# Reordering of work within a slot on all engines, gate and up products issued separately, and the low parts of rotated queries and keys split between GpSimd and VectorE

A Trainium2 kernel in raw Bass, reviewed for correctness before it was run.

## The reference

~~~python
import numpy as np
import jax
import jax.numpy as jnp
def _softmax(x, axis=-1):
    return jax.nn.softmax(x, axis=axis)
def _gelu(x):
    return jax.nn.gelu(x, approximate=True)
def _silu(x):
    return jax.nn.silu(x)
def _sigmoid(x):
    return jax.nn.sigmoid(x)
def _layernorm(x, axis=-1, eps=1e-05):
    m = jnp.mean(x, axis=axis, keepdims=True)
    v = jnp.var(x, axis=axis, keepdims=True)
    return (x - m) / jnp.sqrt(v + eps)
def _scatter_add(tgt, idx, src, axis=0):
    return tgt.at[idx].add(src)
def _segment_sum(src, seg, n):
    return jax.ops.segment_sum(src, seg, n)
kernel_name = 'mk_macaron_d1_jaxref_r4_919c31'
def setup_inputs(seed: int=0):
    np.random.seed(seed)
    _w = jnp.asarray
    def _L0_attn_setup():
        import jax, jax.numpy as jnp
        import numpy as np
        THETA = 10000.0
        def _rope(x, cos, sin):
            xr = x.reshape(*x.shape[:-1], -1, 2)
            x0, x1 = (xr[..., 0], xr[..., 1])
            o0 = x0 * cos - x1 * sin
            o1 = x0 * sin + x1 * cos
            return jnp.stack([o0, o1], axis=-1).reshape(x.shape)
        key = jax.random.key(seed)
        ks = jax.random.split(key, 7)
        B, S, D = (4, 512, 256)
        sd = 1.0 / np.sqrt(D)
        return {'x': jax.random.normal(ks[0], (B, S, D), dtype=jnp.float32), 'wq_w': jax.random.normal(ks[1], (D, D), dtype=jnp.float32) * sd, 'wq_b': jax.random.normal(ks[2], (D,), dtype=jnp.float32) * 0.01, 'wk_w': jax.random.normal(ks[3], (D, D), dtype=jnp.float32) * sd, 'wk_b': jax.random.normal(ks[4], (D,), dtype=jnp.float32) * 0.01, 'wv_w': jax.random.normal(ks[5], (D, D), dtype=jnp.float32) * sd, 'wv_b': jax.random.normal(ks[6], (D,), dtype=jnp.float32) * 0.01}
    _L0_attn_in = _L0_attn_setup()
    def _L0_ffn_setup():
        import jax, jax.numpy as jnp
        import numpy as np
        DIM = 256
        HIDDEN = 768
        SCALE = 1.0 / 127.0
        def _dequant(w_int, dtype):
            return w_int.astype(dtype) * jnp.asarray(SCALE, dtype)
        key = jax.random.key(seed)
        k_x, k_g, k_u, k_d = jax.random.split(key, 4)
        x = jax.random.normal(k_x, (4, 512, DIM), dtype=jnp.float32)
        w_gate = jax.random.randint(k_g, (HIDDEN, DIM), -127, 128, dtype=jnp.int32)
        w_up = jax.random.randint(k_u, (HIDDEN, DIM), -127, 128, dtype=jnp.int32)
        w_down = jax.random.randint(k_d, (DIM, HIDDEN), -127, 128, dtype=jnp.int32)
        return {'x': x, 'w_gate': w_gate, 'w_up': w_up, 'w_down': w_down}
    _L0_ffn_in = _L0_ffn_setup()
    _d = {'L0_attn_x': _L0_attn_in['x'], 'L0_attn_wq_w': _L0_attn_in['wq_w'], 'L0_attn_wq_b': _L0_attn_in['wq_b'], 'L0_attn_wk_w': _L0_attn_in['wk_w'], 'L0_attn_wk_b': _L0_attn_in['wk_b'], 'L0_attn_wv_w': _L0_attn_in['wv_w'], 'L0_attn_wv_b': _L0_attn_in['wv_b'], 'L0_ffn_w_gate': _L0_ffn_in['w_gate'], 'L0_ffn_w_up': _L0_ffn_in['w_up'], 'L0_ffn_w_down': _L0_ffn_in['w_down']}
    _x0 = _d['L0_attn_x']
    _d['L0_attn_x'] = jax.random.normal(jax.random.fold_in(jax.random.key(seed), 1), (16, 512, 256), dtype=_x0.dtype)
    del _x0
    return _d
def reference(L0_attn_x, L0_attn_wq_w, L0_attn_wq_b, L0_attn_wk_w, L0_attn_wk_b, L0_attn_wv_w, L0_attn_wv_b, L0_ffn_w_gate, L0_ffn_w_up, L0_ffn_w_down):
    def _L0_attn_ref(x, wq_w, wq_b, wk_w, wk_b, wv_w, wv_b):
        import jax, jax.numpy as jnp
        import numpy as np
        THETA = 10000.0
        def _rope(x, cos, sin):
            xr = x.reshape(*x.shape[:-1], -1, 2)
            x0, x1 = (xr[..., 0], xr[..., 1])
            o0 = x0 * cos - x1 * sin
            o1 = x0 * sin + x1 * cos
            return jnp.stack([o0, o1], axis=-1).reshape(x.shape)
        B, S, D = x.shape
        q = jnp.einsum('bsd,ed->bse', x, wq_w) + wq_b
        k = jnp.einsum('bsd,ed->bse', x, wk_w) + wk_b
        v = jnp.einsum('bsd,ed->bse', x, wv_w) + wv_b
        inv_freq = 1.0 / THETA ** (jnp.arange(0, D, 2, dtype=jnp.float32) / D)
        ang = jnp.arange(S, dtype=jnp.float32)[:, None] * inv_freq[None, :]
        cos, sin = (jnp.cos(ang), jnp.sin(ang))
        q = _rope(q, cos, sin)
        k = _rope(k, cos, sin)
        scores = jnp.einsum('bqd,bkd->bqk', q, k) / jnp.sqrt(jnp.float32(D))
        probs = jax.nn.softmax(scores.astype(jnp.float32), axis=-1)
        return jnp.einsum('bqk,bkd->bqd', probs, v)
    def _L0_ffn_ref(x, w_gate, w_up, w_down):
        import jax, jax.numpy as jnp
        import numpy as np
        DIM = 256
        HIDDEN = 768
        SCALE = 1.0 / 127.0
        def _dequant(w_int, dtype):
            return w_int.astype(dtype) * jnp.asarray(SCALE, dtype)
        wg = _dequant(w_gate, x.dtype)
        wu = _dequant(w_up, x.dtype)
        wd = _dequant(w_down, x.dtype)
        gate = jnp.einsum('bsd,hd->bsh', x, wg)
        up = jnp.einsum('bsd,hd->bsh', x, wu)
        h = jax.nn.silu(gate) * up
        return jnp.einsum('bsh,dh->bsd', h, wd)
    x = L0_attn_x
    x = x + 0.5 * _L0_ffn_ref(_layernorm(x, axis=-1), L0_ffn_w_gate, L0_ffn_w_up, L0_ffn_w_down)
    x = x + _L0_attn_ref(_layernorm(x, axis=-1), L0_attn_wq_w, L0_attn_wq_b, L0_attn_wk_w, L0_attn_wk_b, L0_attn_wv_w, L0_attn_wv_b)
    x = x + 0.5 * _L0_ffn_ref(_layernorm(x, axis=-1), L0_ffn_w_gate, L0_ffn_w_up, L0_ffn_w_down)
    return x
_drawn_inputs = setup_inputs
def setup_inputs(seed=0):
    import zlib
    import numpy as np
    out = dict(_drawn_inputs(seed))
    spreads = {}
    factors = {'L0_attn_wq_w': 22.76,
     'L0_attn_wq_b': 200.0,
     'L0_attn_wk_w': 22.744,
     'L0_attn_wk_b': 200.0,
     'L0_attn_wv_w': 22.726,
     'L0_attn_wv_b': 200.0}
    for name, (base, spread) in spreads.items():
        noise = np.random.default_rng([zlib.crc32(name.encode()), seed]).standard_normal(out[name].shape)
        drawn = base * np.exp(spread * noise) if base else spread * noise
        out[name] = jnp.asarray(drawn.astype(out[name].dtype))
    for name, factor in factors.items():
        out[name] = (out[name] * factor).astype(out[name].dtype)
    return out
~~~

## The kernel before

This version passed the check below.

~~~python
from contextlib import ExitStack
import numpy as np
import concourse.bass as bass
from concourse import mybir
F32 = mybir.dt.float32
F32R = mybir.dt.float32r
I32 = mybir.dt.int32
ALU = mybir.AluOpType
ACT = mybir.ActivationFunctionType
AX_X = mybir.AxisListType.X
P = 128
BATCHES, TOKENS, D = 16, 512, 256
HIDDEN = 768
TILES = TOKENS // P
DC = D // P
CHUNKS = HIDDEN // P
SLOTS = 2 * CHUNKS
EPS = 1e-5
THETA = 10000.0
WEIGHT_SCALE = 1.0 / 127.0
GATE, UP, DOWN = range(3)
Q, K, V = range(3)
FIRST, ATTEND, SECOND, SECOND_DOWN, AHEAD = "first", "attend", "second", "second_down", "ahead"
LAG = {AHEAD: -1, FIRST: 0, ATTEND: 1, SECOND: 2, SECOND_DOWN: 3}
START, STEADY, STEADY_END, END = -1, 4, 15, BATCHES + 3
ORDER = {
    "chunk": [(s, FIRST if s < CHUNKS else SECOND) for s in range(SLOTS)],
    "norm": [("n3a", SECOND), ("n3b", SECOND), ("n1a", AHEAD), ("n1b", AHEAD), ("n2a", FIRST), ("n2b", FIRST)],
    "turn": [("n2b", ATTEND), ("n3a", SECOND), ("n3b", SECOND), ("n1a", AHEAD), ("p0", ATTEND),
             ("p1", ATTEND), ("n1b", AHEAD), ("p2", ATTEND), ("p3", ATTEND), ("n2a", FIRST)],
    "out": [(f"second{t}", SECOND_DOWN) for t in range(TILES)]
    + [(name, stage) for t in range(TILES) for name, stage in ((f"attend{t}", ATTEND), (f"first{t}", FIRST))],
}
NORM_SLOT = {"n3a": 0, "n3b": 2, "n1a": 4, "n1b": 6, "n2a": 8, "n2b": 10}
def active(stage, i):
    return 0 <= i - LAG[stage] < BATCHES
class Step:
    def __init__(self, i, r=None):
        self.i, self.r = i, r
    def has(self, stage):
        return active(stage, self.i)
    def start(self, kind):
        n = sum(active(stage, j) for j in range(START, self.i) for _, stage in ORDER[kind])
        return n if self.r is None else self.r * len(ORDER[kind]) + n
    def before(self, kind, use):
        names = [name for name, _ in ORDER[kind]]
        return self.start(kind) + sum(active(stage, self.i) for _, stage in ORDER[kind][:names.index(use)])
    def after(self, kind, use):
        stage = dict(ORDER[kind])[use]
        return self.before(kind, use) + active(stage, self.i)
    def norms(self, slot, later=0):
        for name, at in NORM_SLOT.items():
            if (at + later) % SLOTS == slot:
                stage = dict(ORDER["norm"])[name] if at + later < SLOTS else dict(ORDER["turn"])[name]
                if self.has(stage):
                    yield name
    def times(self, stage, per, k):
        n = per * (self.i - LAG[stage]) + k
        return n if self.r is None else self.r * per + n
def reuse(eng, sem, value):
    if not isinstance(value, int) or value > 0:
        eng.wait_ge(sem, value)
def build(nc, x, wq, bq, wk, bk, wv, bv, w_gate, w_up, w_down, rope, out):
    with ExitStack() as ctx:
        def sb(name, shape, dt=F32):
            return ctx.enter_context(nc.sbuf_tensor(name, shape, dt))
        def bank(name):
            return ctx.enter_context(nc.psum_tensor(name, [P, 512], F32))
        def sem(name):
            return ctx.enter_context(nc.semaphore(name))
        ffn_hi, ffn_lo = sb("ffn_hi", [P, 3, DC * HIDDEN], F32R), sb("ffn_lo", [P, 3, DC * HIDDEN], F32R)
        qkv_hi, qkv_lo = sb("qkv_hi", [P, 3, DC * D], F32R), sb("qkv_lo", [P, 3, DC * D], F32R)
        rope_sb = sb("rope_sb", [P, 2, TOKENS])
        ident = sb("ident", [P, P])
        ones = sb("ones", [P, P])
        ones_r = sb("ones_r", [2, P], F32R)
        qk_bias = sb("qk_bias", [P, 2, DC])
        v_bias = sb("v_bias", [2, D])
        v_bias_lo = sb("v_bias_lo", [1, D], F32R)
        v_bias_parts = sb("v_bias_parts", [2, D], F32R)
        minus_half = sb("minus_half", [P, 2])
        lo_squares = sb("lo_squares", [P, 3])
        lo_total = sb("lo_total", [P, 1])
        wide_flag = sb("wide_flag", [1, 1], I32)
        x_in = sb("x_in", [P, TILES, D])
        x_first = sb("x_first", [P, TILES, D])
        mid = sb("mid", [P, 3, TILES, D])
        x_attend, x_norm3, x_second = (mid[:, n] for n in range(3))
        xn = sb("xn", [P, 2, 2, D])
        bn = sb("bn", [P, 2, 2, 6])
        mean_var = sb("mean_var", [P, 2, 2, 2])
        var_eps, minus_mean = sb("var_eps", [P, 2, 2]), sb("minus_mean", [P, 2, 2])
        minus_twice = sb("minus_twice", [P, 2, 2])
        rstd, shift = sb("rstd", [P, 2, 2]), sb("shift", [P, 2, 2])
        xt_hi = {n: sb(f"xt_hi{n}", [P, DC, TOKENS], F32R) for n in (1, 2, 3)}
        xt_lo = {n: sb(f"xt_lo{n}", [P, DC, TOKENS], F32R) for n in (1, 2, 3)}
        gated = sb("gated", [P, 2, TOKENS])
        hid = sb("hid", [P, 3, TOKENS])
        hid_hi = {f: sb(f"hid_hi_{f}", [P, CHUNKS, TOKENS], F32R) for f in (FIRST, SECOND)}
        hid_lo = {f: sb(f"hid_lo_{f}", [P, CHUNKS, TOKENS], F32R) for f in (FIRST, SECOND)}
        turned_qk = sb("turned_qk", [P, 2, DC, TOKENS])
        cross = sb("cross", [P, DC, TOKENS])
        qk_hi, qk_lo = sb("qk_hi", [P, 2, DC, TOKENS], F32R), sb("qk_lo", [P, 2, DC, TOKENS], F32R)
        v_hi, v_lo = sb("v_hi", [P, TILES, D], F32R), sb("v_lo", [P, TILES, D], F32R)
        minus_max, exp_bias = sb("minus_max", [P, TILES]), sb("exp_bias", [P, TILES])
        prob_sum, prob_inv = sb("prob_sum", [P, TILES]), sb("prob_inv", [P, TILES])
        prob = sb("prob", [P, 2, TOKENS])
        pt_hi, pt_lo = sb("pt_hi", [P, TILES, P], F32R), sb("pt_lo", [P, TILES, P], F32R)
        raw = {
            GATE: mid[:].rearrange("p n t d -> p (n t d)")[:, 0:CHUNKS * D],
            UP: mid[:].rearrange("p n t d -> p (n t d)")[:, CHUNKS * D:2 * CHUNKS * D],
            DOWN: turned_qk[:].rearrange("p n c t -> p (n c t)")[:, 0:DC * HIDDEN],
        }
        raw_qkv = {
            Q: cross[:].rearrange("p c t -> p (c t)")[:, 0:DC * D],
            K: cross[:].rearrange("p c t -> p (c t)")[:, DC * D:2 * DC * D],
            V: turned_qk[:].rearrange("p n c t -> p (n c t)")[:, DC * HIDDEN:DC * HIDDEN + DC * D],
        }
        gate_ps, up_ps = [bank("gate_ps0"), bank("gate_ps1")], [bank("up_ps0"), bank("up_ps1")]
        att_ps = [bank("att_ps0"), bank("att_ps1")]
        turn_ps, out_ps = bank("turn_ps"), bank("out_ps")
        setup_ps = [*gate_ps, *up_ps, *att_ps]
        w_loaded = [sem(f"w_loaded{n}") for n in range(6)]
        const_loaded, made, cast, setup_turned, setup_hi, setup_lo = (
            sem(n) for n in ("const_loaded", "made", "cast", "setup_turned", "setup_hi", "setup_lo"))
        bias_split, bias_placed, squared, total_ready, total_copied, flag_ready = (
            sem(n) for n in ("bias_split", "bias_placed", "squared", "total_ready", "total_copied", "flag_ready"))
        x_loaded, x_first_copied, x_second_copied, stored = (
            sem(n) for n in ("x_loaded", "x_first_copied", "x_second_copied", "stored"))
        bn_done, aggregated, spread_ready, rstd_ready, shift_ready, normed = (
            sem(n) for n in ("bn_done", "aggregated", "spread_ready", "rstd_ready", "shift_ready", "normed"))
        twice_ready = sem("twice_ready")
        turned, turned_hi, turned_lo = sem("turned"), sem("turned_hi"), sem("turned_lo")
        gate_ready, up_ready, tanh_ready, silu_ready, hid_ready, hid_hi_ready, hid_lo_ready = (
            sem(n) for n in ("gate_ready", "up_ready", "tanh_ready", "silu_ready", "hid_ready", "hid_hi_ready", "hid_lo_ready"))
        out_ready, out_taken = sem("out_ready"), sem("out_taken")
        qk_ready, qk_taken, rotated, qk_hi_ready, qk_lo_ready = (
            sem(n) for n in ("qk_ready", "qk_taken", "rotated", "qk_hi_ready", "qk_lo_ready"))
        v_ready, v_hi_ready, v_lo_ready = sem("v_ready"), sem("v_hi_ready"), sem("v_lo_ready")
        score_ready, max_ready, bias_ready, exp_ready, inv_ready = (
            sem(n) for n in ("score_ready", "max_ready", "bias_ready", "exp_ready", "inv_ready"))
        gate_blocks = [raw[GATE].rearrange("p (h d) -> p h d", d=D)[:, h, c * P:(c + 1) * P]
                       for c in range(DC) for h in range(CHUNKS)]
        up_blocks = [raw[UP].rearrange("p (h d) -> p h d", d=D)[:, h, c * P:(c + 1) * P]
                     for c in range(DC) for h in range(CHUNKS)]
        down_blocks = [raw[DOWN].rearrange("p (c q h) -> p c h q", c=DC, h=CHUNKS)[:, c, h, :]
                       for h in range(CHUNKS) for c in range(DC)]
        qkv_blocks = {w: [raw_qkv[w].rearrange("p (c d) -> p c d", c=DC)[:, c, dc * P:(dc + 1) * P]
                          for dc in range(DC) for c in range(DC)] for w in (Q, K, V)}
        groups = []
        for n, blocks in ((GATE, gate_blocks), (UP, up_blocks), (DOWN, down_blocks)):
            for g in range(0, len(blocks), 4):
                groups.append((n, blocks[g:g + 4], ffn_hi[:, n, g * P:(g + 4) * P], ffn_lo[:, n, g * P:(g + 4) * P]))
        for w in (Q, K, V):
            groups.append((3 + w, qkv_blocks[w], qkv_hi[:, w, :], qkv_lo[:, w, :]))
        GROUPS = len(groups)
        norm_source = {"n1": x_in, "n2": x_attend, "n3": x_norm3}
        half = {"a": 0, "b": 1}
        def turned_x(parts, name):
            h = half[name[2]]
            return parts[int(name[1])][:, :, h * 2 * P:(h + 1) * 2 * P]
        def chunk_stage(s):
            return FIRST if s < CHUNKS else SECOND
        def run(eng, iteration, steady_end=STEADY_END):
            for i in range(START, STEADY):
                iteration(Step(i))
            with eng.Fori(0, steady_end - STEADY) as r:
                iteration(Step(STEADY, r))
            for i in range(steady_end, END):
                iteration(Step(i))
        block = ctx.enter_context(nc.Block())
        @block.sync
        def _(sp):
            sp.dma_start(raw[GATE].bitcast(I32), w_gate.rearrange("(p h) d -> p (h d)", h=CHUNKS)).then_inc(w_loaded[GATE], 16)
            sp.dma_start(raw[UP].bitcast(I32), w_up.rearrange("(p h) d -> p (h d)", h=CHUNKS)).then_inc(w_loaded[UP], 16)
            sp.dma_start(x_in[:], x[0].rearrange("(p t) d -> p t d", t=TILES)).then_inc(x_loaded, 16)
            sp.dma_start(raw[DOWN].bitcast(I32).rearrange("p (c n) -> p c n", c=DC),
                         w_down.rearrange("(c p) n -> p c n", p=P)).then_inc(w_loaded[DOWN], 16)
            sp.wait_ge(bias_split, 2)
            sp.dma_start(v_bias_parts[1:2, :].bitcast(F32), v_bias_lo[0:1, :].bitcast(F32)).then_inc(bias_placed, 16)
            def batch(s, stage, later=0):
                n = s.i - LAG[stage] + later
                return n if s.r is None else sp.snap(s.r + n)
            def iteration(s):
                if s.has(SECOND_DOWN):
                    finished = out[batch(s, SECOND_DOWN)].rearrange("(p t) d -> p t d", t=TILES)
                    sp.wait_ge(out_taken, s.after("out", "second3"))
                    sp.dma_start(finished, x_second).then_inc(stored, 16)
                if s.has(SECOND):
                    if s.has(SECOND_DOWN):
                        sp.wait_ge(stored, s.times(SECOND_DOWN, 16, 16))
                    else:
                        sp.wait_ge(normed, s.after("norm", "n3b"))
                    sp.dma_start(x_second, x_norm3).then_inc(x_second_copied, 16)
                if s.has(AHEAD):
                    if s.has(FIRST):
                        sp.wait_ge(out_taken, s.after("out", "first3"))
                    else:
                        sp.wait_ge(normed, s.after("norm", "n1b"))
                    sp.dma_start(x_first[:], x_in[:]).then_inc(x_first_copied, 16)
                if active(AHEAD, s.i + 1):
                    coming = x[batch(s, AHEAD, 1)].rearrange("(p t) d -> p t d", t=TILES)
                    sp.wait_ge(x_first_copied, s.times(AHEAD, 16, 16))
                    sp.dma_start(x_in[:], coming).then_inc(x_loaded, 16)
            run(sp, iteration, STEADY_END - 1)
            sp.wait_ge(stored, 16 * BATCHES)
        @block.gpsimd
        def _(pool):
            pool.memset(ident[:], 0.0).then_inc(made, 1)
            pool.memset(ones[:], 1.0).then_inc(made, 1)
            pool.memset(minus_half[:], -0.5).then_inc(made, 1)
            pool.wait_ge(made, 1)
            pool.affine_select(out=ident[:], in_=ident[:], compare_op=ALU.not_equal, fill=1.0,
                               base=0, pattern=[[-1, P]], channel_multiplier=1).then_inc(made, 1)
            def inverse_std(s, name):
                h = half[name[2]]
                n = s.before("norm", name)
                pool.wait_ge(spread_ready, (n + 1) * 2)
                nc.gpsimd.tensor_tensor(rstd[:, h], var_eps[:, h], minus_half[:], ALU.pow).then_inc(rstd_ready, 1)
                pool.wait_ge(rstd_ready, n + 1)
                nc.gpsimd.tensor_tensor(shift[:, h], minus_mean[:, h], rstd[:, h], ALU.mult).then_inc(shift_ready, 1)
            def hidden_lo(s, slot):
                n = s.before("chunk", slot)
                f = chunk_stage(slot)
                pool.wait_ge(hid_hi_ready, n + 1)
                nc.gpsimd.tensor_tensor(hid_lo[f][:, slot % CHUNKS], hid[:, slot % 3],
                                        hid_hi[f][:, slot % CHUNKS].bitcast(F32), ALU.subtract).then_inc(hid_lo_ready, 1)
            def rotate(s, w):
                pool.wait_ge(qk_taken, s.times(ATTEND, 2, w + 1))
                nc.gpsimd.tensor_tensor(turned_qk[:, w, 0], turned_qk[:, w, 0], cross[:, 0], ALU.subtract)
                nc.gpsimd.tensor_tensor(turned_qk[:, w, 1], turned_qk[:, w, 1], cross[:, 1], ALU.add).then_inc(rotated, 1)
            def rotated_lo(s, w):
                pool.wait_ge(qk_hi_ready, s.times(ATTEND, 2, w + 1))
                nc.gpsimd.tensor_tensor(qk_lo[:, w], turned_qk[:, w], qk_hi[:, w].bitcast(F32),
                                        ALU.subtract).then_inc(qk_lo_ready, 1)
            def iteration(s):
                for slot in range(SLOTS):
                    if slot == 2 and s.has(ATTEND):
                        rotated_lo(s, Q)
                    if slot == 3 and s.has(ATTEND):
                        rotated_lo(s, K)
                    if s.has(chunk_stage(slot)):
                        hidden_lo(s, slot)
                    for name in s.norms(slot):
                        inverse_std(s, name)
                    if slot == 1 and s.has(ATTEND):
                        rotate(s, Q)
                    if slot == 2 and s.has(ATTEND):
                        rotate(s, K)
            run(pool, iteration)
        @block.scalar
        def _(act):
            for w, weight in ((Q, wq), (K, wk)):
                act.dma_start(raw_qkv[w], weight.rearrange("(p c) d -> p (c d)", c=DC)).then_inc(w_loaded[3 + w], 16)
            act.dma_start(raw_qkv[V].rearrange("p (c d) -> p c d", c=DC),
                          wv.rearrange("(c p) d -> p c d", p=P)).then_inc(w_loaded[3 + V], 16)
            act.dma_start(rope_sb[:], rope.rearrange("n p t -> p n t")).then_inc(const_loaded, 16)
            for w, bias in ((Q, bq), (K, bk)):
                act.dma_start(qk_bias[:, w], bias.rearrange("(p c) -> p c", c=DC)).then_inc(const_loaded, 16)
            for row in range(2):
                act.dma_start(v_bias[row:row + 1, :], bv.rearrange("(a d) -> a d", a=1)).then_inc(const_loaded, 16)
            for g, (_, _, hi, _) in enumerate(groups):
                act.wait_ge(setup_turned, g + 1)
                nc.scalar.activation(hi, setup_ps[g % len(setup_ps)][:], ACT.Copy).then_inc(setup_hi, 1)
            act.wait_ge(setup_lo, GROUPS)
            for n, scratch in ((GATE, raw[GATE]), (UP, raw[UP]), (DOWN, raw[DOWN])):
                nc.scalar.activation(scratch, ffn_lo[:, n].bitcast(F32), ACT.Square,
                                     accum_out=lo_squares[:, n:n + 1]).then_inc(squared, 1)
            def normalise(s, name):
                n = s.before("norm", name)
                h = half[name[2]]
                act.wait_ge(shift_ready, n + 1)
                before = {"n3a": s.start("turn"), "n3b": s.after("turn", "n2b"), "n1a": s.after("turn", "n3a"),
                          "n1b": s.after("turn", "n3b"), "n2a": s.after("turn", "n1a"), "n2b": s.after("turn", "n1b")}[name]
                reuse(act, turned, before)
                for u in range(2):
                    last = nc.scalar.activation(xn[:, h, u], norm_source[name[:2]][:, 2 * h + u], ACT.Identity,
                                                bias=shift[:, h, u:u + 1], scale=rstd[:, h, u:u + 1])
                last.then_inc(normed, 1)
            def norm_hi(s, name):
                act.wait_ge(turned, s.before("turn", name) + 1)
                if name[:2] == "n1":
                    reuse(act, up_ready, s.after("chunk", CHUNKS - 1))
                elif name == "n2a":
                    reuse(act, v_ready, s.times(FIRST, 2, 0))
                elif name == "n3a":
                    reuse(act, up_ready, s.start("chunk"))
                nc.scalar.activation(turned_x(xt_hi, name), turn_ps[:].rearrange("p (c t) -> p c t", c=DC),
                                     ACT.Copy).then_inc(turned_hi, 1)
            def tanh(s, slot):
                act.wait_ge(gate_ready, s.before("chunk", slot) + 1)
                nc.scalar.activation(gated[:, slot % 2], gate_ps[slot % 2][:], ACT.Tanh,
                                     scale=0.5 * WEIGHT_SCALE).then_inc(tanh_ready, 1)
            def hidden_hi(s, slot):
                f = chunk_stage(slot)
                act.wait_ge(hid_ready, s.before("chunk", slot) + 1)
                if slot == 0:
                    reuse(act, out_ready, s.start("out"))
                if slot == CHUNKS:
                    reuse(act, out_ready, s.after("out", "second3"))
                nc.scalar.activation(hid_hi[f][:, slot % CHUNKS], hid[:, slot % 3], ACT.Copy).then_inc(hid_hi_ready, 1)
            def rotated_hi(s, w):
                act.wait_ge(rotated, s.times(ATTEND, 2, w + 1))
                nc.scalar.activation(qk_hi[:, w], turned_qk[:, w], ACT.Copy).then_inc(qk_hi_ready, 1)
            def values_hi(s, pair):
                if pair == 0:
                    reuse(act, out_ready, s.start("out"))
                act.wait_ge(v_ready, s.times(ATTEND, 2, pair + 1))
                nc.scalar.activation(v_hi[:, 2 * pair:2 * pair + 2], att_ps[pair][:].rearrange("p (u d) -> p u d", u=2),
                                     ACT.Copy).then_inc(v_hi_ready, 1)
            def exponent(s, t):
                reuse(act, turned, s.start("turn") if t < 2 else s.after("turn", f"p{t - 2}"))
                act.wait_ge(bias_ready, s.times(ATTEND, TILES, t + 1))
                nc.scalar.activation(prob[:, t % 2], att_ps[t % 2][:], ACT.Exp, bias=exp_bias[:, t:t + 1],
                                     scale=D ** -0.5, accum_out=prob_sum[:, t:t + 1]).then_inc(exp_ready, 1)
            def prob_hi(s, t):
                act.wait_ge(turned, s.before("turn", f"p{t}") + 1)
                reuse(act, out_ready, s.start("out") if t == 0 else s.after("out", f"attend{t - 1}"))
                nc.scalar.activation(pt_hi[:], turn_ps[:].rearrange("p (k q) -> p k q", k=TILES),
                                     ACT.Copy).then_inc(turned_hi, 1)
            def iteration(s):
                attend = s.has(ATTEND)
                for slot in range(SLOTS):
                    for name in s.norms(slot, 2):
                        norm_hi(s, name)
                    if s.has(chunk_stage(slot)):
                        tanh(s, slot)
                    if attend and 6 <= slot < 6 + TILES:
                        prob_hi(s, slot - 6)
                    if attend and slot == 2:
                        rotated_hi(s, Q)
                    if attend and slot == 3:
                        rotated_hi(s, K)
                        values_hi(s, 0)
                        values_hi(s, 1)
                    if s.has(chunk_stage(slot)):
                        hidden_hi(s, slot)
                    if attend and 5 <= slot < 5 + TILES:
                        exponent(s, slot - 5)
                    for name in s.norms(slot, 1):
                        normalise(s, name)
            run(act, iteration)
        @block.vector
        def _(dve):
            for n in (GATE, UP, DOWN):
                dve.wait_ge(w_loaded[n], 16)
                nc.vector.tensor_copy(raw[n], raw[n].bitcast(I32)).then_inc(cast, 1)
            dve.wait_ge(made, 4)
            nc.vector.tensor_copy(ones_r[:], ones[0:2, :]).then_inc(bias_split, 1)
            dve.wait_ge(const_loaded, 16 * 5)
            nc.vector.tensor_copy(v_bias_parts[0:1, :], v_bias[0:1, :]).then_inc(cast, 1)
            dve.wait_ge(cast, 4)
            nc.vector.tensor_tensor(v_bias_lo[0:1, :], v_bias[0:1, :], v_bias_parts[0:1, :].bitcast(F32),
                                    ALU.subtract).then_inc(bias_split, 1)
            for g, (_, _, hi, lo) in enumerate(groups):
                dve.wait_ge(setup_hi, g + 1)
                nc.vector.tensor_tensor(lo, setup_ps[g % len(setup_ps)][:], hi.bitcast(F32), ALU.subtract).then_inc(setup_lo, 1)
            dve.wait_ge(squared, 3)
            nc.vector.tensor_reduce(lo_total[:], lo_squares[:], AX_X, ALU.add).then_inc(total_ready, 1)
            dve.wait_ge(total_copied, 1)
            nc.vector.tensor_scalar(wide_flag[:], out_ps[0:1, 0:1], 1.0, None, ALU.min).then_inc(flag_ready, 1)
            def statistics(s, name):
                n = s.before("norm", name)
                h = half[name[2]]
                if name == "n1a":
                    dve.wait_ge(x_loaded, s.times(AHEAD, 16, 16))
                elif name == "n3a":
                    dve.wait_ge(out_taken, s.start("out"))
                elif name in ("n2a", "n2b"):
                    dve.wait_ge(out_taken, s.after("out", "first1" if name == "n2a" else "first3"))
                reuse(dve, normed, n - 1)
                for u in range(2):
                    last = nc.vector.bn_stats(bn[:, h, u], norm_source[name[:2]][:, 2 * h + u])
                last.then_inc(bn_done, 1)
                dve.wait_ge(bn_done, n + 1)
                nc.vector.scalar_tensor_tensor(minus_twice[:, h], bn[:, h, :, 1], -1.0, bn[:, h, :, 4],
                                               ALU.mult, ALU.subtract).then_inc(twice_ready, 1)
                for u in range(2):
                    last = nc.vector.bn_aggr(mean_var[:, h, u], bn[:, h, u])
                last.then_inc(aggregated, 1)
                dve.wait_ge(aggregated, n + 1)
                nc.vector.tensor_scalar(var_eps[:, h], mean_var[:, h, :, 1], EPS, None, ALU.add).then_inc(spread_ready, 1)
                dve.wait_ge(twice_ready, n + 1)
                nc.vector.tensor_scalar(minus_mean[:, h], minus_twice[:, h], 0.5, None, ALU.mult).then_inc(spread_ready, 1)
            def norm_lo(s, name):
                dve.wait_ge(turned_hi, s.before("turn", name) + 1)
                nc.vector.tensor_tensor(turned_x(xt_lo, name), turn_ps[:].rearrange("p (c t) -> p c t", c=DC),
                                        turned_x(xt_hi, name).bitcast(F32), ALU.subtract).then_inc(turned_lo, 1)
            def hidden(s, slot):
                n = s.before("chunk", slot)
                dve.wait_ge(tanh_ready, n + 1)
                nc.vector.scalar_tensor_tensor(gated[:, slot % 2], gated[:, slot % 2], 1.0, gate_ps[slot % 2][:],
                                               ALU.add, ALU.mult).then_inc(silu_ready, 1)
                dve.wait_ge(silu_ready, n + 1)
                dve.wait_ge(up_ready, n + 1)
                reuse(dve, hid_lo_ready, n - 2)
                nc.vector.tensor_tensor(hid[:, slot % 3], gated[:, slot % 2], up_ps[slot % 2][:],
                                        ALU.mult).then_inc(hid_ready, 1)
            def rope_products(s, w):
                dve.wait_ge(qk_ready, s.times(ATTEND, 2, w + 1))
                if w == K:
                    dve.wait_ge(rotated, s.times(ATTEND, 2, 1))
                cos, sin = rope_sb[:, 0], rope_sb[:, 1]
                for ps, c, table, product in ((att_ps[0], 0, cos, turned_qk[:, w, 0]), (att_ps[0], 0, sin, turned_qk[:, w, 1]),
                                              (att_ps[1], 1, sin, cross[:, 0]), (att_ps[1], 1, cos, cross[:, 1])):
                    last = nc.vector.scalar_tensor_tensor(product, ps[:], qk_bias[:, w, c:c + 1], table, ALU.add, ALU.mult)
                last.then_inc(qk_taken, 1)
            def values_lo(s, pair):
                dve.wait_ge(v_hi_ready, s.times(ATTEND, 2, pair + 1))
                nc.vector.tensor_tensor(v_lo[:, 2 * pair:2 * pair + 2], att_ps[pair][:].rearrange("p (u d) -> p u d", u=2),
                                        v_hi[:, 2 * pair:2 * pair + 2].bitcast(F32), ALU.subtract).then_inc(v_lo_ready, 1)
            def row_max(s, t):
                dve.wait_ge(score_ready, s.times(ATTEND, TILES, t + 1))
                nc.vector.tensor_reduce(minus_max[:, t:t + 1], att_ps[t % 2][:], AX_X, ALU.max,
                                        negate=True).then_inc(max_ready, 1)
                dve.wait_ge(max_ready, s.times(ATTEND, TILES, t + 1))
                nc.vector.tensor_scalar(exp_bias[:, t:t + 1], minus_max[:, t:t + 1], D ** -0.5, None,
                                        ALU.mult).then_inc(bias_ready, 1)
            def prob_lo(s, t):
                dve.wait_ge(turned_hi, s.before("turn", f"p{t}") + 1)
                nc.vector.tensor_tensor(pt_lo[:], turn_ps[:].rearrange("p (k q) -> p k q", k=TILES),
                                        pt_hi[:].bitcast(F32), ALU.subtract).then_inc(turned_lo, 1)
                nc.vector.reciprocal(prob_inv[:, t:t + 1], prob_sum[:, t:t + 1]).then_inc(inv_ready, 1)
            def attended(s, t):
                dve.wait_ge(out_ready, s.before("out", f"attend{t}") + 1)
                dve.wait_ge(inv_ready, s.times(ATTEND, TILES, t + 1))
                if t == 0:
                    reuse(dve, x_second_copied, s.times(ATTEND, 16, 0))
                nc.vector.scalar_tensor_tensor(x_norm3[:, t], out_ps[:, 0:D], prob_inv[:, t:t + 1], x_attend[:, t],
                                               ALU.mult, ALU.add).then_inc(out_taken, 1)
            def fed(s, stage, t, name, source, target):
                dve.wait_ge(out_ready, s.before("out", f"{name}{t}") + 1)
                if t == 0 and stage == FIRST:
                    dve.wait_ge(x_first_copied, s.times(FIRST, 16, 16))
                if t == 0 and stage == SECOND_DOWN:
                    dve.wait_ge(x_second_copied, s.times(SECOND_DOWN, 16, 16))
                nc.vector.scalar_tensor_tensor(target[:, t], out_ps[:, 0:D], 0.25 * WEIGHT_SCALE ** 3, source[:, t],
                                               ALU.mult, ALU.add).then_inc(out_taken, 1)
            def iteration(s):
                attend = s.has(ATTEND)
                for slot in range(SLOTS):
                    for name in s.norms(slot, 2):
                        norm_lo(s, name)
                    if attend and 7 <= slot < 7 + TILES:
                        attended(s, slot - 7)
                    if s.has(chunk_stage(slot)):
                        hidden(s, slot)
                    if attend and 6 <= slot < 6 + TILES:
                        prob_lo(s, slot - 6)
                    if s.has(SECOND_DOWN) and 1 <= slot < 1 + TILES:
                        fed(s, SECOND_DOWN, slot - 1, "second", x_second, x_second)
                    if s.has(FIRST) and 7 <= slot < 7 + TILES:
                        fed(s, FIRST, slot - 7, "first", x_first, x_attend)
                    if attend and slot == 1:
                        rope_products(s, Q)
                    if attend and slot == 2:
                        rope_products(s, K)
                    if attend and slot == 3:
                        values_lo(s, 0)
                        values_lo(s, 1)
                    if attend and 5 <= slot < 5 + TILES:
                        row_max(s, slot - 5)
                    for name in s.norms(slot):
                        statistics(s, name)
            run(dve, iteration)
        @block.tensor
        def _(pe):
            pe.wait_ge(made, 4)
            for g, (weight, blocks, _, _) in enumerate(groups):
                if weight < 3:
                    pe.wait_ge(cast, weight + 1)
                else:
                    pe.wait_ge(w_loaded[weight], 16)
                reuse(pe, setup_lo, g - len(setup_ps) + 1)
                for n, b in enumerate(blocks):
                    last = nc.tensor.transpose(setup_ps[g % len(setup_ps)][:, n * P:(n + 1) * P], b, ident[:])
                last.then_inc(setup_turned, 1)
            pe.wait_ge(total_ready, 1)
            nc.tensor.matmul(out_ps[0:1, 0:1], lo_total[:], ones[:, 0:1], start=True, stop=True).then_inc(total_copied, 1)
            pe.wait_ge(bias_split, 2)
            pe.wait_ge(bias_placed, 16)
            pe.wait_ge(const_loaded, 16 * 5)
            pe.wait_ge(flag_ready, 1)
            wide = pe.value_load(wide_flag[0:1, 0:1], min_val=0, max_val=1)
            def products(out, terms):
                for n, (lhs_t, rhs) in enumerate(terms):
                    last = nc.tensor.matmul(out, lhs_t, rhs, start=(n == 0), stop=(n == len(terms) - 1))
                return last
            def program(ffn_passes):
                def norm_turn(s, name):
                    h = half[name[2]]
                    pe.wait_ge(normed, s.start("norm") if name == "n2b" else s.after("norm", name))
                    reuse(pe, turned_lo, s.before("turn", name))
                    for u in range(2):
                        for c in range(DC):
                            last = nc.tensor.transpose(turn_ps[:, c * 2 * P + u * P:c * 2 * P + (u + 1) * P],
                                                       xn[:, h, u, c * P:(c + 1) * P], ident[:])
                    last.then_inc(turned, 1)
                def chunk(s, slot):
                    n = s.before("chunk", slot)
                    h = slot % CHUNKS
                    norm = 1 if slot < CHUNKS else 3
                    if h == 0:
                        pe.wait_ge(turned_lo, s.start("turn") if norm == 1 else s.after("turn", "n3b"))
                    reuse(pe, hid_ready, n - 1)
                    for w, ps, ready in ((GATE, gate_ps, gate_ready), (UP, up_ps, up_ready)):
                        terms = []
                        for c in range(DC):
                            hi, lo = (part[:, w, c * HIDDEN + h * P:c * HIDDEN + (h + 1) * P] for part in (ffn_hi, ffn_lo))
                            terms += [(hi, xt_hi[norm][:, c]), (hi, xt_lo[norm][:, c]), (lo, xt_hi[norm][:, c])][:ffn_passes]
                        products(ps[slot % 2][:], terms).then_inc(ready, 1)
                def down(s, f, name, t, chunks_done):
                    if t == 0:
                        pe.wait_ge(hid_lo_ready, chunks_done)
                    reuse(pe, out_taken, s.before("out", f"{name}{t}"))
                    terms = []
                    for h in range(CHUNKS):
                        hi, lo = (part[f][:, h, t * P:(t + 1) * P] for part in (hid_hi, hid_lo))
                        w_hi, w_lo = (part[:, DOWN, h * D:(h + 1) * D] for part in (ffn_hi, ffn_lo))
                        terms += [(hi, w_hi), (lo, w_hi), (hi, w_lo)][:ffn_passes]
                    products(out_ps[:, 0:D], terms).then_inc(out_ready, 1)
                def project(s, w):
                    if w == Q:
                        pe.wait_ge(turned_lo, s.after("turn", "n2b"))
                        reuse(pe, exp_ready, s.times(ATTEND, TILES, 0))
                    else:
                        pe.wait_ge(qk_taken, s.times(ATTEND, 2, 1))
                    for c in range(DC):
                        terms = []
                        for dc in range(DC):
                            hi, lo = (part[:, w, (dc * DC + c) * P:(dc * DC + c + 1) * P] for part in (qkv_hi, qkv_lo))
                            terms += [(hi, xt_hi[2][:, dc]), (hi, xt_lo[2][:, dc]), (lo, xt_hi[2][:, dc])]
                        last = products(att_ps[c][:], terms)
                    last.then_inc(qk_ready, 1)
                def values(s, pair):
                    pe.wait_ge(qk_taken, s.times(ATTEND, 2, 2))
                    for u in range(2):
                        at = (2 * pair + u) * P
                        terms = [(ones_r[:], v_bias_parts[:])]
                        for dc in range(DC):
                            hi, lo = (part[:, V, dc * D:(dc + 1) * D] for part in (qkv_hi, qkv_lo))
                            x_hi, x_lo = xt_hi[2][:, dc, at:at + P], xt_lo[2][:, dc, at:at + P]
                            terms += [(x_hi, hi), (x_hi, lo), (x_lo, hi)]
                        last = products(att_ps[pair][:, u * D:(u + 1) * D], terms)
                    last.then_inc(v_ready, 1)
                def scores(s, t):
                    if t == 0:
                        pe.wait_ge(qk_lo_ready, s.times(ATTEND, 2, 2))
                    if t < 2:
                        pe.wait_ge(v_lo_ready, s.times(ATTEND, 2, t + 1))
                    else:
                        pe.wait_ge(exp_ready, s.times(ATTEND, TILES, t - 1))
                    terms = []
                    for c in range(DC):
                        q_hi, q_lo = (part[:, Q, c, t * P:(t + 1) * P] for part in (qk_hi, qk_lo))
                        terms += [(q_hi, qk_hi[:, K, c]), (q_hi, qk_lo[:, K, c]), (q_lo, qk_hi[:, K, c])]
                    products(att_ps[t % 2][:], terms).then_inc(score_ready, 1)
                def prob_turn(s, t):
                    pe.wait_ge(exp_ready, s.times(ATTEND, TILES, t + 1))
                    reuse(pe, turned_lo, s.before("turn", f"p{t}"))
                    for k in range(TILES):
                        last = nc.tensor.transpose(turn_ps[:, k * P:(k + 1) * P], prob[:, t % 2, k * P:(k + 1) * P], ident[:])
                    last.then_inc(turned, 1)
                def weigh(s, t):
                    pe.wait_ge(turned_lo, s.after("turn", f"p{t}"))
                    reuse(pe, out_taken, s.before("out", f"attend{t}"))
                    terms = []
                    for k in range(TILES):
                        terms += [(pt_hi[:, k], v_hi[:, k]), (pt_hi[:, k], v_lo[:, k]), (pt_lo[:, k], v_hi[:, k])]
                    products(out_ps[:, 0:D], terms).then_inc(out_ready, 1)
                def iteration(s):
                    attend = s.has(ATTEND)
                    for slot in range(SLOTS):
                        for name in s.norms(slot, 2):
                            norm_turn(s, name)
                        if attend and 7 <= slot < 7 + TILES:
                            weigh(s, slot - 7)
                        if s.has(chunk_stage(slot)):
                            chunk(s, slot)
                        if attend and 6 <= slot < 6 + TILES:
                            prob_turn(s, slot - 6)
                        if s.has(SECOND_DOWN) and 1 <= slot < 1 + TILES:
                            down(s, SECOND, "second", slot - 1, s.start("chunk"))
                        if s.has(FIRST) and 7 <= slot < 7 + TILES:
                            down(s, FIRST, "first", slot - 7, s.after("chunk", CHUNKS - 1))
                        if attend and slot == 1:
                            project(s, Q)
                        if attend and slot == 2:
                            project(s, K)
                        if attend and slot == 3:
                            values(s, 0)
                            values(s, 1)
                        if attend and 5 <= slot < 5 + TILES:
                            scores(s, slot - 5)
                run(pe, iteration)
            with pe.If(wide > 0):
                program(3)
            with pe.Else():
                program(2)
def rope_tables():
    inv_freq = (1.0 / np.float32(THETA) ** (np.arange(0, D, 2, dtype=np.float32) / np.float32(D))).astype(np.float32)
    token = np.arange(TOKENS).reshape(P, TILES).T.reshape(-1).astype(np.float32)
    angle = inv_freq[:, None] * token[None, :]
    return np.stack([np.cos(angle), np.sin(angle)]).astype(np.float32)
INPUTS = ["L0_attn_x", "L0_attn_wq_w", "L0_attn_wq_b", "L0_attn_wk_w", "L0_attn_wk_b", "L0_attn_wv_w",
          "L0_attn_wv_b", "L0_ffn_w_gate", "L0_ffn_w_up", "L0_ffn_w_down"]
def kernel(**inputs):
    import concourse.bacc as bacc
    from concourse.bass_utils import run_bass_kernel_spmd
    nc = bacc.Bacc("TRN2", target_bir_lowering=False, num_devices=1)
    arrays = {name: np.ascontiguousarray(inputs[name]) for name in INPUTS}
    arrays["rope"] = rope_tables()
    args = [nc.dram_tensor(f"in_{name}", a.shape, mybir.dt.from_np(a.dtype), kind="ExternalInput").ap()
            for name, a in arrays.items()]
    out = nc.dram_tensor("out", (BATCHES, TOKENS, D), F32, kind="ExternalOutput").ap()
    build(nc, *args, out)
    result = run_bass_kernel_spmd(nc, [{f"in_{name}": a for name, a in arrays.items()}], core_ids=[0])
    return result.results[0]["out"]
~~~

## The change

The change shortens the critical path of each pipeline slot. TensorE issues the gate product first, so that tanh and the first half of the SiLU product overlap the attention output and the up product. Normalisation transposes move behind the chunk work, and probability transposes behind the `down` products. The residual of the rotated key moves from GpSimd to VectorE, and `q_lo_ready` and `k_lo_ready` replace the shared `qk_lo_ready`.

~~~diff
--- before.py
+++ after.py
@@ -133,10 +133,10 @@
         turned, turned_hi, turned_lo = sem("turned"), sem("turned_hi"), sem("turned_lo")
         gate_ready, up_ready, tanh_ready, silu_ready, hid_ready, hid_hi_ready, hid_lo_ready = (
             sem(n) for n in ("gate_ready", "up_ready", "tanh_ready", "silu_ready", "hid_ready", "hid_hi_ready", "hid_lo_ready"))
         out_ready, out_taken = sem("out_ready"), sem("out_taken")
-        qk_ready, qk_taken, rotated, qk_hi_ready, qk_lo_ready = (
-            sem(n) for n in ("qk_ready", "qk_taken", "rotated", "qk_hi_ready", "qk_lo_ready"))
+        qk_ready, qk_taken, rotated, qk_hi_ready, q_lo_ready, k_lo_ready = (
+            sem(n) for n in ("qk_ready", "qk_taken", "rotated", "qk_hi_ready", "q_lo_ready", "k_lo_ready"))
         v_ready, v_hi_ready, v_lo_ready = sem("v_ready"), sem("v_hi_ready"), sem("v_lo_ready")
         score_ready, max_ready, bias_ready, exp_ready, inv_ready = (
             sem(n) for n in ("score_ready", "max_ready", "bias_ready", "exp_ready", "inv_ready"))
         gate_blocks = [raw[GATE].rearrange("p (h d) -> p h d", d=D)[:, h, c * P:(c + 1) * P]
@@ -228,26 +228,24 @@
             def rotate(s, w):
                 pool.wait_ge(qk_taken, s.times(ATTEND, 2, w + 1))
                 nc.gpsimd.tensor_tensor(turned_qk[:, w, 0], turned_qk[:, w, 0], cross[:, 0], ALU.subtract)
                 nc.gpsimd.tensor_tensor(turned_qk[:, w, 1], turned_qk[:, w, 1], cross[:, 1], ALU.add).then_inc(rotated, 1)
-            def rotated_lo(s, w):
-                pool.wait_ge(qk_hi_ready, s.times(ATTEND, 2, w + 1))
-                nc.gpsimd.tensor_tensor(qk_lo[:, w], turned_qk[:, w], qk_hi[:, w].bitcast(F32),
-                                        ALU.subtract).then_inc(qk_lo_ready, 1)
+            def query_lo(s):
+                pool.wait_ge(qk_hi_ready, s.times(ATTEND, 2, 1))
+                nc.gpsimd.tensor_tensor(qk_lo[:, Q], turned_qk[:, Q], qk_hi[:, Q].bitcast(F32),
+                                        ALU.subtract).then_inc(q_lo_ready, 1)
             def iteration(s):
                 for slot in range(SLOTS):
-                    if slot == 2 and s.has(ATTEND):
-                        rotated_lo(s, Q)
-                    if slot == 3 and s.has(ATTEND):
-                        rotated_lo(s, K)
                     if s.has(chunk_stage(slot)):
                         hidden_lo(s, slot)
                     for name in s.norms(slot):
                         inverse_std(s, name)
                     if slot == 1 and s.has(ATTEND):
                         rotate(s, Q)
                     if slot == 2 and s.has(ATTEND):
                         rotate(s, K)
+                    if slot == 3 and s.has(ATTEND):
+                        query_lo(s)
             run(pool, iteration)
         @block.scalar
         def _(act):
             for w, weight in ((Q, wq), (K, wk)):
@@ -320,26 +318,27 @@
                                      ACT.Copy).then_inc(turned_hi, 1)
             def iteration(s):
                 attend = s.has(ATTEND)
                 for slot in range(SLOTS):
+                    if s.has(chunk_stage(slot)):
+                        tanh(s, slot)
+                    for name in s.norms(slot, 1):
+                        normalise(s, name)
                     for name in s.norms(slot, 2):
                         norm_hi(s, name)
                     if s.has(chunk_stage(slot)):
-                        tanh(s, slot)
-                    if attend and 6 <= slot < 6 + TILES:
-                        prob_hi(s, slot - 6)
+                        hidden_hi(s, slot)
                     if attend and slot == 2:
                         rotated_hi(s, Q)
                     if attend and slot == 3:
-                        rotated_hi(s, K)
                         values_hi(s, 0)
                         values_hi(s, 1)
-                    if s.has(chunk_stage(slot)):
-                        hidden_hi(s, slot)
+                    if attend and slot == 4:
+                        rotated_hi(s, K)
+                    if attend and 6 <= slot < 6 + TILES:
+                        prob_hi(s, slot - 6)
                     if attend and 5 <= slot < 5 + TILES:
                         exponent(s, slot - 5)
-                    for name in s.norms(slot, 1):
-                        normalise(s, name)
             run(act, iteration)
         @block.vector
         def _(dve):
             for n in (GATE, UP, DOWN):
@@ -385,13 +384,15 @@
             def norm_lo(s, name):
                 dve.wait_ge(turned_hi, s.before("turn", name) + 1)
                 nc.vector.tensor_tensor(turned_x(xt_lo, name), turn_ps[:].rearrange("p (c t) -> p c t", c=DC),
                                         turned_x(xt_hi, name).bitcast(F32), ALU.subtract).then_inc(turned_lo, 1)
-            def hidden(s, slot):
+            def silu(s, slot):
                 n = s.before("chunk", slot)
                 dve.wait_ge(tanh_ready, n + 1)
                 nc.vector.scalar_tensor_tensor(gated[:, slot % 2], gated[:, slot % 2], 1.0, gate_ps[slot % 2][:],
                                                ALU.add, ALU.mult).then_inc(silu_ready, 1)
+            def hidden(s, slot):
+                n = s.before("chunk", slot)
                 dve.wait_ge(silu_ready, n + 1)
                 dve.wait_ge(up_ready, n + 1)
                 reuse(dve, hid_lo_ready, n - 2)
                 nc.vector.tensor_tensor(hid[:, slot % 3], gated[:, slot % 2], up_ps[slot % 2][:],
@@ -404,8 +405,12 @@
                 for ps, c, table, product in ((att_ps[0], 0, cos, turned_qk[:, w, 0]), (att_ps[0], 0, sin, turned_qk[:, w, 1]),
                                               (att_ps[1], 1, sin, cross[:, 0]), (att_ps[1], 1, cos, cross[:, 1])):
                     last = nc.vector.scalar_tensor_tensor(product, ps[:], qk_bias[:, w, c:c + 1], table, ALU.add, ALU.mult)
                 last.then_inc(qk_taken, 1)
+            def key_lo(s):
+                dve.wait_ge(qk_hi_ready, s.times(ATTEND, 2, 2))
+                nc.vector.tensor_tensor(qk_lo[:, K], turned_qk[:, K], qk_hi[:, K].bitcast(F32),
+                                        ALU.subtract).then_inc(k_lo_ready, 1)
             def values_lo(s, pair):
                 dve.wait_ge(v_hi_ready, s.times(ATTEND, 2, pair + 1))
                 nc.vector.tensor_tensor(v_lo[:, 2 * pair:2 * pair + 2], att_ps[pair][:].rearrange("p (u d) -> p u d", u=2),
                                         v_hi[:, 2 * pair:2 * pair + 2].bitcast(F32), ALU.subtract).then_inc(v_lo_ready, 1)
@@ -438,27 +443,31 @@
                                                ALU.mult, ALU.add).then_inc(out_taken, 1)
             def iteration(s):
                 attend = s.has(ATTEND)
                 for slot in range(SLOTS):
-                    for name in s.norms(slot, 2):
-                        norm_lo(s, name)
+                    if s.has(chunk_stage(slot)):
+                        silu(s, slot)
                     if attend and 7 <= slot < 7 + TILES:
                         attended(s, slot - 7)
                     if s.has(chunk_stage(slot)):
                         hidden(s, slot)
-                    if attend and 6 <= slot < 6 + TILES:
-                        prob_lo(s, slot - 6)
+                    for name in s.norms(slot, 2):
+                        norm_lo(s, name)
                     if s.has(SECOND_DOWN) and 1 <= slot < 1 + TILES:
                         fed(s, SECOND_DOWN, slot - 1, "second", x_second, x_second)
                     if s.has(FIRST) and 7 <= slot < 7 + TILES:
                         fed(s, FIRST, slot - 7, "first", x_first, x_attend)
+                    if attend and 6 <= slot < 6 + TILES:
+                        prob_lo(s, slot - 6)
                     if attend and slot == 1:
                         rope_products(s, Q)
                     if attend and slot == 2:
                         rope_products(s, K)
                     if attend and slot == 3:
                         values_lo(s, 0)
                         values_lo(s, 1)
+                    if attend and slot == 4:
+                        key_lo(s)
                     if attend and 5 <= slot < 5 + TILES:
                         row_max(s, slot - 5)
                     for name in s.norms(slot):
                         statistics(s, name)
@@ -495,21 +504,21 @@
                         for c in range(DC):
                             last = nc.tensor.transpose(turn_ps[:, c * 2 * P + u * P:c * 2 * P + (u + 1) * P],
                                                        xn[:, h, u, c * P:(c + 1) * P], ident[:])
                     last.then_inc(turned, 1)
-                def chunk(s, slot):
+                def chunk(s, slot, w, ps, ready):
                     n = s.before("chunk", slot)
                     h = slot % CHUNKS
                     norm = 1 if slot < CHUNKS else 3
-                    if h == 0:
+                    if w == GATE and h == 0:
                         pe.wait_ge(turned_lo, s.start("turn") if norm == 1 else s.after("turn", "n3b"))
-                    reuse(pe, hid_ready, n - 1)
-                    for w, ps, ready in ((GATE, gate_ps, gate_ready), (UP, up_ps, up_ready)):
-                        terms = []
-                        for c in range(DC):
-                            hi, lo = (part[:, w, c * HIDDEN + h * P:c * HIDDEN + (h + 1) * P] for part in (ffn_hi, ffn_lo))
-                            terms += [(hi, xt_hi[norm][:, c]), (hi, xt_lo[norm][:, c]), (lo, xt_hi[norm][:, c])][:ffn_passes]
-                        products(ps[slot % 2][:], terms).then_inc(ready, 1)
+                    if w == GATE:
+                        reuse(pe, hid_ready, n - 1)
+                    terms = []
+                    for c in range(DC):
+                        hi, lo = (part[:, w, c * HIDDEN + h * P:c * HIDDEN + (h + 1) * P] for part in (ffn_hi, ffn_lo))
+                        terms += [(hi, xt_hi[norm][:, c]), (hi, xt_lo[norm][:, c]), (lo, xt_hi[norm][:, c])][:ffn_passes]
+                    products(ps[slot % 2][:], terms).then_inc(ready, 1)
                 def down(s, f, name, t, chunks_done):
                     if t == 0:
                         pe.wait_ge(hid_lo_ready, chunks_done)
                     reuse(pe, out_taken, s.before("out", f"{name}{t}"))
@@ -544,9 +553,10 @@
                         last = products(att_ps[pair][:, u * D:(u + 1) * D], terms)
                     last.then_inc(v_ready, 1)
                 def scores(s, t):
                     if t == 0:
-                        pe.wait_ge(qk_lo_ready, s.times(ATTEND, 2, 2))
+                        pe.wait_ge(q_lo_ready, s.times(ATTEND, 1, 1))
+                        pe.wait_ge(k_lo_ready, s.times(ATTEND, 1, 1))
                     if t < 2:
                         pe.wait_ge(v_lo_ready, s.times(ATTEND, 2, t + 1))
                     else:
                         pe.wait_ge(exp_ready, s.times(ATTEND, TILES, t - 1))
@@ -570,20 +580,22 @@
                     products(out_ps[:, 0:D], terms).then_inc(out_ready, 1)
                 def iteration(s):
                     attend = s.has(ATTEND)
                     for slot in range(SLOTS):
-                        for name in s.norms(slot, 2):
-                            norm_turn(s, name)
+                        if s.has(chunk_stage(slot)):
+                            chunk(s, slot, GATE, gate_ps, gate_ready)
                         if attend and 7 <= slot < 7 + TILES:
                             weigh(s, slot - 7)
                         if s.has(chunk_stage(slot)):
-                            chunk(s, slot)
-                        if attend and 6 <= slot < 6 + TILES:
-                            prob_turn(s, slot - 6)
+                            chunk(s, slot, UP, up_ps, up_ready)
+                        for name in s.norms(slot, 2):
+                            norm_turn(s, name)
                         if s.has(SECOND_DOWN) and 1 <= slot < 1 + TILES:
                             down(s, SECOND, "second", slot - 1, s.start("chunk"))
                         if s.has(FIRST) and 7 <= slot < 7 + TILES:
                             down(s, FIRST, "first", slot - 7, s.after("chunk", CHUNKS - 1))
+                        if attend and 6 <= slot < 6 + TILES:
+                            prob_turn(s, slot - 6)
                         if attend and slot == 1:
                             project(s, Q)
                         if attend and slot == 2:
                             project(s, K)
~~~

## The check

The check is the build for the chip, then a run in the instruction-level simulator with its race detector on. The run must end, and the outputs must be finite and agree with the reference within bounds. The ways it can end:

A. it passes
B. a data race: two accesses to the same memory (SBUF, PSUM or DRAM) that nothing orders, a PSUM bank conflict among them
C. a semaphore race: a wait that different increments can meet, or an increment or clear that is not ordered with a wait and can change what the wait sees
D. deadlock or hang: instructions wait on each other for ever, whether the build finds the cycle, the simulator stops, or the run times out
E. NaN or inf turns up in an output or on the way
F. wrong values: finite, but they differ from the reference by more than the check allows
G. a read of memory that was never written or still holds another tile's data, or an access out of bounds
H. the build refuses the kernel: no space, an operand or instruction that the hardware rules do not allow, or a check of the builder such as low-precision accumulation
I. the chip stops the program with an error

## The review, before the run

The main risk is a pure ordering fault. Every engine's slot body was permuted, while many waits are counts taken from `ORDER`.

**Order against counts.** `turn` expects n2b, n3a, n3b, n1a, p0, p1, n1b, p2, p3, n2a. Norm turns fall in slots 0, 2, 4, 6, 8, 10 and p0 to p3 in slots 6 to 9. In slots 6 and 8 TensorE runs `norm_turn` before `prob_turn`, ScalarE `norm_hi` before `prob_hi`, and VectorE `norm_lo` before `prob_lo`. All three keep n1a before p0 and n1b before p2. For `out`, `weigh` still precedes `down(FIRST)`, and `attended` precedes `fed`. Both sides match.

**Gate and up banks.** Only the GATE call runs `reuse(pe, hid_ready, n - 1)`. UP follows on the same queue, so it inherits the wait. A count of n-1 means chunk n-2, the last user of both banks and of `gated[:, slot % 2]`, has finished `hidden`. Parity holds in the tail: at i=16 slot 6 follows slots 10 and 11, so n-2 is slot 10, also even. `hid[:, slot % 3]` also lines up there: slot 6 and slot 9 share index 0.

**Normalised input.** GATE(0) now precedes the n2b turn but waits `s.start("turn")`, which covers n1a and n1b of the previous iteration (2 at i=0). GATE(6) waits for n3b, whose `norm_lo` is in slot 4. n1a overwrites `xt_hi[1]` only after `up_ready` reaches the count for chunk 5.

**Split of the low parts.** `qk_hi_ready` still gets Q then K, now in slots 2 and 4. `query_lo` waits for 2(i-1)+1 and `key_lo` for 2(i-1)+2. `key_lo` reads `turned_qk[:, K]`, written by GpSimd. ScalarE waited on `rotated` before raising `qk_hi_ready`, so that write is ordered transitively. Each new semaphore rises once per batch. `s.times(ATTEND, 1, 1)` gives 1 at i=1 and r+4 in the loop, equal to the batches done.

**Reuse of those buffers.** The next `rope_products` waits `qk_ready`. TensorE raises it after `scores(0)` has waited on both low-part semaphores, so the `turned_qk` and `qk_hi` readers are finished. `cross` is safe: K's products wait for Q's `rotated`. The next batch's Q products follow `k_lo_ready`, which implies K's `rotated`. Earlier score readers of `qk_lo` precede the new projection on TensorE.

**Deadlock.** The moved waits were followed to their producers:
- `normalise` in odd slot s needs `statistics` and `inverse_std` of slot s-1; neither needs ScalarE work from slot s.
- `weigh(t)`, between GATE and UP in slot 7+t, needs `prob_lo(t)` from slot 6+t. That needs that slot's `prob_hi` and `prob_turn`, and `fed` from `down` issued earlier.
- `key_lo` in slot 4 needs `rotated_hi(K)`, which follows `hidden_hi(4)`; VectorE has already issued `hidden(4)`.
- `query_lo` in slot 3 needs `rotated_hi(Q)` from ScalarE slot 2 and `rotate(Q)` from GpSimd slot 1.
- `scores(0)` in slot 5 needs slots 3 and 4 only.

No edge points to a later slot.

**Other buffers.**
- `xn`: the `before` table in `normalise` names the last turn of the same half, always at an earlier slot.
- `x_norm3`: `normalise` n3b in slot 3 reaches `attended` in slot 7 through `normed`, TensorE and `out_ready`.
- `att_ps`: `project`, `values` and `scores` keep their waits on `exp_ready`, `qk_taken` and `v_lo_ready`.
- `turn_ps` is rewritten only after `turned_lo`; `pt_hi` waits `out_ready` of the previous `weigh`.
- `prob_sum`: `prob_hi(t)` follows `exponent(t)` on ScalarE, so `turned_hi` covers the reciprocal's read.
- Same-engine dependencies keep `silu_ready`, `inv_ready` and `out_taken`.

**Build and numerics.** No name refers to the removed `qk_lo_ready` or `rotated_lo`. About 55 semaphores are used, against the 256 on the core, of which some are reserved (Trainium skill, page "Trainium Kernel Development and Optimization"). `key_lo` has the same shape and F32R output as the old GpSimd form, and both inputs start at partition 0. The arithmetic is the same fp32 subtraction, and each matmul group keeps its start and stop flags.

Least trust goes to the hand-over of `turned_qk[:, K]` and `qk_hi[:, K]` to `key_lo`, a new cross-engine reader whose ordering is transitive. It closes.

A 0.92, B 0.03, C 0.01, D 0.02, E 0.002, F 0.005, G 0.003, H 0.008, I 0.002
Forecast: A

## The result

The version passed the check.

## Why

The change permutes each engine's slot body and splits one producer in two. It holds because every count still matches issue order and each new cross-engine edge has a wait. The pass shows no race, stall or wrong value in the run; the explanations below come from the code. Every slip named is not run.

**Shared counters `turned`, `turned_hi`, `turned_lo`.** `ORDER["turn"]` puts n1a before p0 and n1b before p2. In slots 6 and 8 TensorE issues `norm_turn` before `prob_turn`, ScalarE `norm_hi` before `prob_hi`, and VectorE `norm_lo` before `prob_lo`. If VectorE alone ran `prob_lo` first in slot 6, it would wait through `prob_hi` for `prob_turn`, while `prob_turn` waits for n1a's `turned_lo`, queued behind the waiting `prob_lo`. That is a deadlock.

**First gate product.** GATE(0) now stands ahead of the n2b transposes on TensorE. Its wait is `s.start("turn") if norm == 1`, which excludes this iteration's n2b. A wait for `s.after("turn", "n2b")` there would make TensorE wait on work behind it in its own queue. GATE(6) does wait for n3b, but that turn belongs to slot 4.

**Banks of the split chunk.** Only the GATE call runs `reuse(pe, hid_ready, n - 1)`. UP follows on the same queue, so both banks are free: chunk n-2, the last user of that parity, has finished `hidden`. In the tail, at i=16, slot 6 follows slots 10 and 11, so n-2 is slot 10 and parity holds. Without that wait, matmuls could overwrite a bank VectorE still reads.

**The key residual on VectorE.** GpSimd's `rotate` writes `turned_qk[:, K]`. ScalarE waits `rotated`, copies to `qk_hi[:, K]` and raises `qk_hi_ready`. `key_lo` waits `s.times(ATTEND, 2, 2)`, so it sees both. A count of 1 would be met by the query's copy and let `key_lo` read keys too early.

**Consumer of the two residuals.** `scores(0)` waits on `q_lo_ready` and `k_lo_ready`, each `s.times(ATTEND, 1, 1)`: 1 at i=1 and r+4 in the loop, equal to batches done. Without the second wait nothing else would cover the key part: `v_lo_ready` comes from `values_lo` in slot 3, before `key_lo` in slot 4. The next batch's `rope_products` follow `qk_ready`, which TensorE raises only after `scores(0)` passed both waits.

**`x_attend` and `out_ps`.** In slot 7+t VectorE still runs `attended(t)`, which reads `x_attend[:, t]`, before `fed(FIRST, t)` overwrites it. TensorE keeps `weigh` before `down`, so `out_ready` and `out_taken` agree with `ORDER["out"]`.

**`x_in` reload.** The next load waits `x_first_copied`, and the copy that raises it waits in steady state for `first3`. TensorE issues `down` for `first3` in slot 10, after the slot 8 n1b transposes that waited on `normed`. The moved `norm_turn` keeps that chain.

**Not settled.** TensorE takes one of `program(3)` and `program(2)` by a flag from the weights. Which one the check took is not shown, and at least the other is not run. No timing is printed, so a gain in speed is not shown. No version with a wait removed is shown either.

## On a chip

The pass printed here does not show timing: the Trainium skill page "SBUF — State Buffer" states that a VectorE instruction with two SBUF inputs contends with GpSimd instructions that read SBUF, and `key_lo` is now such an instruction, so either engine may be held up. How F32R rounding on a chip compares with the simulator, and whether the reordering is faster there, rests on nothing shown.

## The review in hindsight

The forecast was right. The deciding steps were checking the new order on TensorE, ScalarE and VectorE against `ORDER`, and following `key_lo` back through `qk_hi_ready` and `rotated` to GpSimd, then forward through `k_lo_ready` to the next `rope_products`. The tail parity count at i=16 was also worked with real numbers.

Three gaps are real, though none changes the outcome. "No edge points to a later slot" closes a list of five entries that leaves out other moved waits, such as that of `norm_hi` on `turned`. The reload of `x_in`, which is released indirectly through the moved `norm_turn`, is not listed. The two TensorE programs behind `pe.If(wide > 0)` are not mentioned as separate paths, though the change edits code traced into both.

## What to carry to other kernels

When work is reordered under counting semaphores, write down the new issue order on every engine and compare it with the order the counts assume, because one engine out of step can deadlock a shared counter. When a wait stays put while its producer moves, check that the producer is not now behind it on the same queue. When one of two results moves to another engine, trace both its inputs and its consumer's wait, and the reuse of its buffers in the next batch.
